# A change to a kernel

A Trainium2 kernel in raw Bass. Each change is traced through the code before it is run; then its result is given, and at the end why.

## The inputs

From the reference program:

~~~python
kernel_name = 'mk_xattn_ffn_d1_seqx_r4_6dcad5'
~~~

The reference program's inputs, by name, type and shape:

~~~text
x: float32 [4, 512, 512]
ctx_512: float32 [4, 512, 128]
L0_xattn_W0: float32 [8, 128, 64]
L0_xattn_a_self0: float32 [8, 64]
L0_xattn_a_neigh0: float32 [8, 64]
L0_xattn_b0: float32 [8, 64]
L0_xattn_W1: float32 [8, 512, 64]
L0_xattn_a_self1: float32 [8, 64]
L0_xattn_a_neigh1: float32 [8, 64]
L0_xattn_b1: float32 [8, 64]
L0_ffn_router_w: float32 [32, 512]
L0_ffn_e_bias: float32 [32]
L0_ffn_W_gate: float32 [32, 512, 256]
L0_ffn_W_up: float32 [32, 512, 256]
L0_ffn_W_down: float32 [32, 256, 512]
L0_ffn_shared_gate: float32 [512, 512]
L0_ffn_shared_up: float32 [512, 512]
L0_ffn_shared_down: float32 [512, 512]
~~~

## The kernel

This version passes the check below. Parts that the changes do not touch are left out, as marked.

~~~python
import concourse.bass as bass
from concourse import mybir
from contextlib import ExitStack
GRAPHS, SEQ, D = 4, 512, 512
P = 128
TPG = SEQ // P
TILES = GRAPHS * TPG
TOKENS = GRAPHS * SEQ
F_IN, HEADS, F_OUT = 128, 8, 64
F_HID = HEADS * F_OUT
KC = D // P
EXPERTS, GROUPS, GSIZE, TOP_GROUPS, TOP_K = 32, 8, 4, 3, 4
INNER = 256
IC = INNER // P
CAP = 80
ROW = D + EXPERTS
SCALE = 2.5
# ... lines 18 to 31 stand in the diff
LOGIT_FACTOR = 4.1
ROUNDING = 160000.0
def xattn_moe(nc, x, ctx_in, W0, a_self0, a_neigh0, b0, W1, a_self1, a_neigh1, b1,
              router_w, e_bias, W_gate, W_up, W_down, shared_gate, shared_up, shared_down, out):
    f32, u32, f32r = mybir.dt.float32, mybir.dt.uint32, mybir.dt.float32r
    ALU = mybir.AluOpType
# ... lines 38 to 40 left out
    out_rows = out.rearrange("g s d -> (g s) d")
    ctx_rows = ctx_in.rearrange("g s f -> (g s) f")
    idx_dram = [nc.dram_tensor(f"idx_dram{g}", (SEQ, 1), u32).ap() for g in range(GRAPHS)]
    rows_dram = nc.dram_tensor("rows_dram", (TOKENS, ROW), f32).ap()
    att_dram = [nc.dram_tensor(f"att_dram{g}", (SEQ + 1, D), f32).ap() for g in range(GRAPHS)]
    es = ExitStack()
    with es:
        def sb(name, shape, dt=f32):
            return es.enter_context(nc.sbuf_tensor(name, shape, dt))
        def sem(name):
            return es.enter_context(nc.semaphore(name))
        def over(name, shape, at, dt=f32):
            return nc.alloc_sbuf_tensor_at(name, shape, dt, offset=at)
# ... lines 54 to 61 left out
        at_gT = nc.sbuf_base
        gT = sb("gT", [P, 2, KC, D], f32r)
        uT = sb("uT", [P, 2, KC, D], f32r)
        at_dT = nc.sbuf_base
        dT = sb("dT", [P, 2, KC, D], f32r)
        at_ring = nc.sbuf_base
        ring = sb("ring", [P, 3, 3072])
        at_w = nc.sbuf_base
        wts = sb("wts", [P, 2, KC + 1, F_HID], f32r)
        at_hT = nc.sbuf_base
# ... lines 72 to 74 left out
        sg = sb("sg", [P, 2, SEQ])
        at_xn = nc.sbuf_base
        xn = sb("xn", [P, TPG, D])
        xn_odd = over("xn_odd", [P, TPG, D], at_ring)
        xns = [xn, xn_odd, xn, xn_odd]
        w_raw = over("w_raw", [P, KC + 1, F_HID], at_w + 4 * (KC + 1) * F_HID)
        w1_raw = over("w1_raw", [P, HEADS, KC, F_OUT], at_w + 4 * (KC + 1) * F_HID)
        w1_low_parts = over("w1_low_parts", [P, HEADS, KC, F_OUT], at_w + 4 * (KC + 1) * F_HID, f32r)
# ... lines 83 to 91 left out
        b1raw = over("b1raw", [P, F_HID], at_hT + 4 * 6 * SEQ)
# ... lines 93 to 99 left out
        h1T = [over(f"h1T{i}", [P, 2, KC, SEQ], at_ring + 4 * 2 * KC * SEQ * i, f32r) for i in range(2)]
        ctxT = [over(f"ctxT{i}", [P, 2, SEQ], at, f32r) for i, at in
                enumerate((at_ring + 4 * 4 * KC * SEQ, at_xn + 4 * 2 * D))]
        nb = over("nb", [P, 2, SEQ], at_hT)
        eb = over("eb", [P, 2, SEQ], at_hT + 4 * 2 * SEQ)
        tb = over("tb", [P, 2, SEQ], at_hT + 4 * 4 * SEQ)
        e2 = over("e2", [P, 2, SEQ], at_hT + 4 * 6 * SEQ)
        f2 = over("f2", [P, TPG, SEQ], at_th)
        absw = over("absw", [P, KC + 1, F_HID], at_dT, f32r)
# ... lines 109 to 112 left out
        normed_high_low = [over(f"normed{i}", [P, 2 * 2 * KC * SEQ], at, f32r) for i, at in enumerate((at_room, at_xs))]
# ... lines 114 to 116 left out
        ob = room[:, 0:TPG * D].rearrange("p (t d) -> p t d", t=TPG)
# ... lines 118 to 123 left out
        minus_one = sb("minus_one", [P, 1])
# ... lines 125 to 132 left out
        tok = sb("tok", [CAP, EXPERTS], u32)
        PAIR = 2 * TPG
        at = [0]
        def in_w(name, parts, *dims, dt=f32):
# ... lines 137 to 140 left out
            return over(name, [parts, *dims], at_w + at[0] - n, dt)
        rth = in_w("rth", P, GRAPHS, TPG, EXPERTS)
        S = in_w("S", P, PAIR, EXPERTS)
# ... lines 144 to 146 left out
        rgm = in_w("rgm", P, PAIR, 8)
        den = in_w("den", P, PAIR)
        sel = in_w("sel", P, TILES, EXPERTS)
        wd = in_w("wd", P, TILES, EXPERTS)
        kk1 = in_w("kk1", P, CAP)
        kk = in_w("kk", EXPERTS, CAP)
# ... lines 153 to 166 stand in the diff
        ld_sh = [sem(f"ld_sh{i}") for i in range(4)]
        ld_w0, ld_b0, ld_w1, ld_b1 = sem("ld_w0"), sem("ld_b0"), sem("ld_w1"), sem("ld_b1")
        ld_eb, ld_chk = sem("ld_eb"), sem("ld_chk")
        ld_gate_up = [sem(f"ld_gate_up{i}") for i in range(RING)]
        ld_down = [sem(f"ld_down{i}") for i in range(RING)]
        consts, ones_ready, ones_stored = sem("consts"), sem("ones_ready"), sem("ones_stored")
        top_done, idx_done, idxg_ready = sem("top_done"), sem("idx_done"), sem("idxg_ready")
        idx_stored = [sem(f"idx_stored{g}") for g in range(GRAPHS)]
        idx2_ready = [sem(f"idx2_ready{g}") for g in range(GRAPHS)]
# ... lines 176 to 182 left out
        x1_ready = [sem(f"x1_ready{g}") for g in range(GRAPHS)]
        dve = sem("dve")
        bn_done = sem("bn_done")
        ve_ready, pow_ready, ln_ready, xn_ready = sem("ve_ready"), sem("pow_ready"), sem("ln_ready"), sem("xn_ready")
        rows_x = [[sem(f"rows_x{i}{t}") for t in range(TPG)] for i in range(2)]
        rows_w = sem("rows_w")
        r_full, r_act, sel_ready, wd_ready = sem("r_full"), sem("r_act"), sem("sel_ready"), sem("wd_ready")
        x1_stored = [sem(f"x1_stored{g}") for g in range(GRAPHS)]
# ... lines 191 to 198 stand in the diff
        groups = ("T0", "T1", "W00", "W01", "T2", "T3", "CS", "W02", "RW", "BN1", "W03", "BN2", "W10", "W11", "W12",
                  "W13", "W20", "W21", "X0", "X1", "X2", "X3", "W22", "W23", "X4", "X5", "X6", "X7", "X8", "X9",
                  "X10", "X11", "L0", "L1", "X12", "X13", "X14", "X15", "L2", "L3", "SEL", "MERGE", "TOK", "EXP")
        GROUP = {step: i for i, step in enumerate(groups)}
        QUIET = 14
        split_groups = [GROUP[f"T{g}"] for g in range(GRAPHS)] + [GROUP[f"W{i}{c}"] for i in range(3) for c in range(KC)]
        split_groups += [GROUP["RW"]] + [GROUP[f"X{n}"] for n in range(TILES)]
        low_no = {n: i for i, n in enumerate(sorted(split_groups))}
# ... lines 207 to 232 stand in the diff
            return bank[6 + use_no[u] % 2]
        def out_read(u):
            kind, n = u
            if kind == "B":
# ... lines 237 to 244 stand in the diff
            return ring_at[e % RING][:, 1024:2048].rearrange("p (c i) -> p c i", c=KC)
        def ring_down(e):
            return ring_at[e % RING][:, 2048:3072].rearrange("p (c d) -> p c d", c=IC)
        arow = sb("arow", [P, 2, 2, KC])
        sums = sb("sums", [P, 2, KC])
# ... lines 250 to 300 left out
        def slow_sync(sp):
            stores = 0
            sp.wait_ge(tp_free, QUIET)
            sp.wait_ge(tp_low, sum(n < QUIET for n in low_no))
            sp.wait_ge(l1_full, TILES)
            with sp.Fori(0, TILES) as i:
                sp.dma_start(g_x, x_rows[bass.ds(i * P, P), :]).then_inc(g_load, 16)
                held(sp, g_dve, i * DVE_M + DVE_M)
                sp.dma_start(mask_dram[bass.ds(i * P, P), :], g_e).then_inc(g_store, 16)
                held(sp, g_store, i * 16 + 16)
            dve, stores, act = TILES * DVE_M, TILES * 16, 0
            for layer in range(2):
# ... lines 313 to 318 left out
                with sp.Fori(0, TILES) as i:
                    src = ctx_rows if layer == 0 else hid_dram[0]
                    sp.dma_start(g_x[:, 0:src.shape[1]], src[bass.ds(i * P, P), :]).then_inc(g_load, 16)
                    held(sp, g_act, i * ACT_F + (act + ACT_F))
                    sp.dma_start(sn_dram[:, bass.ds(i * P, P)], g_snT).then_inc(g_store, 16)
                    sp.dma_start(feat_dram[bass.ds(i * P, P), :], g_feat).then_inc(g_store, 16)
                    held(sp, g_store, i * 32 + (stores + 32))
                act, dve, stores = act + TILES * ACT_F, dve + TILES * DVE_F, stores + TILES * 32
                with sp.Fori(0, GRAPHS) as g:
                    with sp.Fori(0, TPG) as t:
                        with sp.Fori(0, HEADS) as h:
                            i = g * (TPG * HEADS) + t * HEADS + h
                            rows = g * SEQ + t * P
                            sp.dma_start(g_mask, mask_dram[bass.ds(rows, P), :]).then_inc(g_load, 16)
                            sp.dma_start(g_neigh, sn_dram[bass.ds(h + HEADS, 1), bass.ds(g * SEQ, SEQ)]
                                         .to_broadcast([P, SEQ])).then_inc(g_load, 16)
                            sp.dma_start(g_self, sn_dram[bass.ds(h, 1), bass.ds(rows, P)].rearrange("a p -> p a"),
                                         allow_slow_non_contiguous=True).then_inc(g_load, 16)
                            sp.dma_start(g_f, feat_dram[bass.ds(g * SEQ, SEQ), bass.ds(h * F_OUT, F_OUT)]
                                         .rearrange("(c p) o -> p c o", p=P)).then_inc(g_load, 16)
                            sp.dma_start(g_b, a_pair[layer][2][bass.ds(h, 1), :].to_broadcast([P, F_OUT])).then_inc(g_load, 16)
                            held(sp, g_dve, i * DVE_S + (dve + DVE_S))
                            sp.dma_start(hid_dram[layer][bass.ds(rows, P), bass.ds(h * F_OUT, F_OUT)], g_h).then_inc(g_store, 16)
# ... lines 342 to 346 left out
            sp.wait_ge(idxg_ready, GRAPHS)
            for g in range(GRAPHS):
# ... lines 349 to 353 left out
            for g in range(GRAPHS):
# ... lines 355 to 357 left out
        def slow_pool(pool):
# ... lines 359 to 361 left out
            for g in range(GRAPHS):
                pool.wait_ge(idx2_ready[g], 16 * TPG)
            pool.wait_ge(g_done, 1)
            pool.iota(ix2[:, :].rearrange("p (g t) -> p g t", g=GRAPHS), [[SEQ, GRAPHS], [1, TPG]], base=0,
                      channel_multiplier=TPG).then_inc(g_pool, 1)
            pool.wait_ge(g_pool, TILES + 1)
            for t in range(TILES):
                pool.indirect_dma_start(
                    out=xs[:, t, :], out_offset=None, in_=hid_dram[1],
                    in_offset=bass.IndirectOffsetOnAxis(ap=ix2[:, t:t + 1], axis=0),
                    compute_op=ALU.add).then_inc(g_added, 16)
# ... lines 373 to 375 left out
            for t in range(TPG * EARLY):
                pool.indirect_dma_start(
                    out=xs[:, t, :], out_offset=None, in_=att_dram[t // TPG],
                    in_offset=bass.IndirectOffsetOnAxis(ap=ix2[:, t:t + 1], axis=0),
                    compute_op=ALU.add).then_inc(g_added, 16)
            pool.wait_ge(g_added, 16 * (TILES + TPG * EARLY))
            pool.sem_inc(g_settled)
        def slow_vector(v):
# ... lines 384 to 386 left out
            with v.Fori(0, TILES) as i:
# ... lines 388 to 391 left out
                step(v.tensor_scalar(g_ve, g_mv[:, 1:2], EPS, None, ALU.add), n + 3)
# ... lines 393 to 395 left out
                step(v.tensor_scalar(g_r, g_r, -0.5, 1.5, ALU.mult, ALU.add), n + 6)
                step(v.tensor_tensor(g_r, g_r, g_r0, ALU.mult), n + 7)
                step(v.tensor_scalar(g_tmp, g_x, g_mv[:, 0:1], g_r, ALU.subtract, ALU.mult), n + 8)
                step(v.tensor_scalar(g_p, g_tmp, -1.0, 1.0, ALU.mult, ALU.add), n + 9)
                step(v.tensor_scalar(g_e, g_p, MASK, None, ALU.mult), n + 10)
            dve, loads, act, pe = TILES * DVE_M, TILES * 16, 0, 0
            for layer in range(2):
# ... lines 403 to 412 left out
                with v.Fori(0, S_ROUNDS) as i:
# ... lines 414 to 417 left out
                    step(v.tensor_tensor(g_e, g_p, g_mask, ALU.add), n + 2)
                    step(v.reduce_max(g_max, g_e, axis=AX.X), n + 3)
# ... lines 420 to 423 left out
                    step(v.scalar_tensor_tensor(g_z, bank[1][:, 0:F_OUT], g_sum, g_b, ALU.mult, ALU.add), n + 6)
                    v.wait_ge(g_act, i * ACT_S + (act + 4))
                    step(v.tensor_scalar(g_ez, g_ez, 1.0, -1.0, ALU.min, ALU.add), n + 7)
                    step(v.scalar_tensor_tensor(g_h, g_z, 0.0, g_ez, ALU.max, ALU.add), n + 8)
                dve, pe, act, loads = dve + S_ROUNDS * DVE_S, pe + S_ROUNDS * PE_S, act + S_ROUNDS * ACT_S, loads + S_ROUNDS * 80
            v.wait_ge(g_settled, 1)
        def slow_scalar(act_e):
            act, pe, dve, loads = 0, 0, TILES * DVE_M, TILES * 16
            for layer in range(2):
                kc = 1 if layer == 0 else KC
                with act_e.Fori(0, TILES) as i:
                    act_e.wait_ge(g_pe, i * PE_F + (pe + 1))
                    act_e.activation(g_xT[:, 0:kc, :], bank[0][:, 0:kc * P].rearrange("p (c n) -> p c n", c=kc), ACT.Copy).then_inc(g_act, 1)
                    act_e.wait_ge(g_pe, i * PE_F + (pe + 3))
                    act_e.activation(g_snT, bank[0][0:2 * HEADS, 0:P], ACT.Copy).then_inc(g_act, 1)
                dve, pe, act, loads = dve + TILES * DVE_F, pe + TILES * PE_F, act + TILES * ACT_F, loads + TILES * 16
                with act_e.Fori(0, S_ROUNDS) as i:
                    act_e.wait_ge(g_load, i * 80 + (loads + 80))
                    act_e.activation(g_e, g_neigh, ACT.Identity, bias=g_self).then_inc(g_act, 1)
                    act_e.wait_ge(g_dve, i * DVE_S + (dve + 4))
                    act_e.activation(g_tmp, g_e, ACT.Exp, bias=g_max, accum_out=g_sum).then_inc(g_act, 1)
                    act_e.wait_ge(g_pe, i * PE_S + (pe + 1))
                    act_e.activation(g_pT, bank[0][:, :], ACT.Copy).then_inc(g_act, 1)
# ... lines 447 to 449 left out
        def slow_tensor(pe_e):
            act, pe, dve, loads = 0, 0, TILES * DVE_M, TILES * 16
            pe_e.wait_ge(tp_free, QUIET)
            pe_e.wait_ge(tp_low, sum(n < QUIET for n in low_no))
# ... lines 454 to 488 left out
        def _(sp):
# ... lines 490 to 496 left out
            def store_x1(g):
                sp.wait_ge(x1_ready[g], 16 * TPG)
                sp.dma_start(out[g].rearrange("(p t) d -> p t d", p=P),
                             xs[:, TPG * g:TPG * g + TPG, :]).then_inc(x1_stored[g], 16)
# ... lines 501 to 505 left out
            def store_weights(g):
                sp.wait_ge(wd_ready, g // 2 + 1)
                sp.dma_start(rows_dram[SEQ * g:SEQ * g + SEQ, D:ROW].rearrange("(p t) e -> p t e", p=P),
                             wd[:, TPG * g:TPG * g + TPG, :]).then_inc(rows_w, 16)
            def load_out(g):
                if g:
                    sp.wait_ge(whole_stored[g - 1], 16)
                else:
                    sp.wait_ge(gu_full, hidden_no["S", KC - 1] + 1)
                sp.wait_ge(x1_stored[g], 16)
                sp.dma_start(ob, out[g].rearrange("(p t) d -> p t d", p=P)).then_inc(ld_out[g], 16)
            def store_whole(g):
                sp.wait_ge(d_ready, TPG * (g + 1))
                sp.dma_start(out[g].rearrange("(p t) d -> p t d", p=P), ob).then_inc(whole_stored[g], 16)
            def load_gate_up(e):
                sp.dma_start(ring_gate(e), W_gate[e].rearrange("(p c) i -> p c i", c=KC)).then_inc(ld_gate_up[e % RING], 16)
                sp.dma_start(ring_up(e), W_up[e].rearrange("(p c) i -> p c i", c=KC)).then_inc(ld_gate_up[e % RING], 16)
            def load_down(e):
                sp.dma_start(ring_down(e), W_down[e].rearrange("(c p) d -> p c d", p=P)).then_inc(ld_down[e % RING], 16)
# ... lines 525 to 532 left out
            for g in range(GRAPHS):
# ... lines 534 to 541 left out
            for i, a in enumerate((a_self0, a_neigh0, a_self1, a_neigh1)):
# ... lines 543 to 556 left out
            load_gate_up(1)
            load_down(1)
# ... lines 559 to 561 left out
            load_gate_up(2)
            load_down(2)
# ... lines 564 to 566 left out
            load_out(0)
            for n in range(3 * TPG, 4 * TPG):
                store_rows(n)
            sp.wait_ge(tp_full, GROUP["X15"] + 1)
            for t in range(TPG):
                sp.wait_ge(rows_x[1][t], 32)
            load_gate_up(0)
            load_down(0)
# ... lines 575 to 581 stand in the diff
                store_weights(g)
# ... lines 583 to 588 stand in the diff
                    load_gate_up(e)
                if e > RING:
                    sp.wait_ge(down_low, e - RING)
                    load_down(e - 1)
        @block.gpsimd
        def _(pool):
# ... lines 595 to 603 left out
            def index_twice(g):
                pool.wait_ge(idx_stored[g], 16)
                for t in range(TPG * g, TPG * g + TPG):
                    pool.indirect_dma_start(
                        out=ix2[:, t:t + 1], out_offset=None, in_=idx_dram[g],
                        in_offset=bass.IndirectOffsetOnAxis(ap=ixg[:, t:t + 1], axis=0)).then_inc(idx2_ready[g], 16)
            def add_attention(g):
                pool.wait_ge(idx2_ready[g], 16 * TPG)
                pool.wait_ge(ones_stored, 16 * GRAPHS)
# ... lines 613 to 615 left out
                for t in range(TPG * g, TPG * g + TPG):
                    pool.indirect_dma_start(
                        out=xs[:, t, :], out_offset=None, in_=att_dram[g],
                        in_offset=bass.IndirectOffsetOnAxis(ap=ix2[:, t:t + 1], axis=0),
                        compute_op=ALU.add).then_inc(x1_ready[g], 16)
# ... lines 621 to 628 left out
            def gather(e):
                if e >= XRING:
                    pool.wait_ge(*out_read(("Y", e - XRING)))
                pool.indirect_dma_start(
                    out=xg[e % XRING][:, :], out_offset=None, in_=rows_dram,
                    in_offset=bass.IndirectOffsetOnAxis(ap=tok[:, e:e + 1], axis=0)).then_inc(xg_ready[e % XRING], 16)
            def order_keys(g):
                pool.wait_ge(pow_ready, GRAPHS)
                pool.wait_ge(tp_full, GROUP["X11"] + 1)
                pool.wait_ge(rows_x[0][0], 32)
# ... lines 639 to 658 stand in the diff
            index_twice(0)
            add_attention(0)
            store_indices(1)
            store_indices(2)
            index_twice(1)
            index_twice(2)
# ... lines 665 to 674 left out
            power(3)
            for n in range(0, 4):
                order_keys(n)
            for t in range(TPG):
                pool.wait_ge(rows_x[0][t], 32)
# ... lines 680 to 694 stand in the diff
            act.wait_ge(b1_ready, 1)
            act.activation(warm[:, :], minus_one[0:1, :], ACT.Exp)
            def evac(n, dst, width=512, parts=P, shape=None, func=ACT.Copy):
                act.wait_ge(tp_full, n + 1)
                src = bank[n % 2][0:parts, 0:width]
# ... lines 700 to 706 left out
            def first_high():
                act.wait_ge(ld_w0, 16)
                act.activation(w0(HIGH), w_raw[:, KC, :], ACT.Copy).then_inc(w_high, 1)
            def second_high(c):
                act.wait_ge(ld_w1, 16)
                act.activation(w1(HIGH, c), w1_raw[:, :, c, :], ACT.Copy).then_inc(w_high, 1)
# ... lines 713 to 715 left out
            def column_sums_out():
                act.wait_ge(tp_full, GROUP["CS"] + 1)
                act.activation(sums[:, :, :], bank[GROUP["CS"] % 2][:, 0:4 * KC].rearrange("p (b n two) -> p b n two", b=2, two=2)[:, :, :, 0],
                               ACT.Copy).then_inc(tp_free, 1)
# ... lines 720 to 728 left out
            def below(n):
# ... lines 730 to 733 left out
                act.activation(nb[:, n % 2, :], bank[2 + c][:, :], ACT.Relu, bias=b0n[:, c:c + 1],
                               scale=-1.0).then_inc(n_ready, 1)
            def exponent(n):
# ... lines 737 to 739 left out
                act.activation(eb[:, n % 2, :], nb[:, n % 2, :], ACT.Exp, scale=-1.0).then_inc(e_ready, 1)
            def hidden_high(n):
# ... lines 742 to 745 left out
                act.activation(h1T[g % 2][:, HIGH, c, :], tb[:, n % 2, :], ACT.Identity,
                               bias=minus_one[:, :]).then_inc(h1_high, 1)
            def second(n):
# ... lines 749 to 751 left out
                else:
                    act.wait_ge(b1_ready, 2)
                    act.wait_ge(ones_stored, 16 * GRAPHS)
                act.activation(e2[:, n % 2, :], out_bank(("B", n))[:, :], ACT.Exp, bias=minus_one[:, :]).then_inc(e2_ready, 1)
# ... lines 756 to 760 left out
            def normed(n):
# ... lines 762 to 771 left out
                act.activation(xns[g][:, t, :], xs[:, n, :], ACT.Identity, bias=nmr[:, n:n + 1],
                               scale=rstd[:, n:n + 1]).then_inc(xn_ready, 1)
            def rows_high(n):
                g, t = divmod(n, TPG)
                if g >= 2 and t == 0:
                    act.wait_ge(xn_ready, TPG * (2 * g - 2))
                    for b in range(2 * (g - 2), 2 * (g - 1)):
                        act.wait_ge(x1_stored[b], 16)
                evac(GROUP[f"X{n}"], xT(g, HIGH)[:, :, P * t:P * t + P], shape=KC)
            def logits(g):
# ... lines 782 to 784 left out
                else:
                    act.wait_ge(f2_stored[2 + g % 2], 16 * GRAPHS)
                act.activation(sg[0:EXPERTS, g % 2, :], out_bank(("R", g))[0:EXPERTS, :], ACT.Tanh, scale=0.5).then_inc(r_act, 1)
            def logits_out(g):
                evac(GROUP[f"L{g}"], rth[:, g, :, :], TPG * EXPERTS, shape=TPG)
            def silu(u):
                kind, n = u
                i = hidden_no[u]
                cols = SEQ if kind == "S" else 2 * CAP
                act.wait_ge(gu_full, i + 1)
                if i >= 2:
                    act.wait_ge(h_ready, i - 1)
                else:
                    act.wait_ge(f2_stored[i], 16 * GRAPHS)
                act.activation(th[:, i % 2, 0:cols], bank[2 + i % 2][:, 0:cols], ACT.Silu).then_inc(gu_act, 1)
            def shared_high(u):
                i, n = hidden_no[u], u[1]
                act.wait_ge(gu_free, i + 1)
                if n % KC == 0 and n:
                    act.wait_ge(y_full, output_no["D", n - 1] + 1)
                act.activation(hT[:, HIGH, n % KC, :], th[:, i % 2, :], ACT.Copy).then_inc(s_high, 1)
# ... lines 806 to 808 left out
            def merge_out():
                act.wait_ge(rows_x[0][2], 32)
                evac(GROUP["MERGE"], key2, GRAPHS * CAP, parts=EXPERTS)
            def tokens_out():
                evac(GROUP["TOK"], tok[:, :], EXPERTS, parts=CAP)
            def spread(e):
                if e >= 3:
                    act.wait_ge(gu_full, hidden_no["E", e - 3] + 1)
                evac(GROUP["EXP"] + e, xgT[:, e % 3, :, :], KC * CAP, shape=KC)
            def split_down(e):
                act.wait_ge(ld_down[e % RING], 16 * (e // RING + 1))
                if e:
                    act.wait_ge(y_full, output_no["Y", e - 1] + 1)
# ... lines 822 to 840 stand in the diff
            below(0)
            exponent(0)
            below(1)
            second_high(0)
            exponent(1)
# ... lines 846 to 955 left out
            silu(("S", 0))
            rows_high(4)
            rows_high(5)
            shared_high(("S", 0))
            silu(("S", 1))
            rows_high(6)
            rows_high(7)
            shared_high(("S", 1))
            for n in range(8, 12):
                normed(n)
            silu(("S", 2))
# ... lines 967 to 971 left out
            shared_high(("S", 2))
            silu(("S", 3))
# ... lines 974 to 976 left out
            shared_high(("S", 3))
# ... lines 978 to 981 left out
            silu(("S", 4))
# ... lines 983 to 989 left out
            shared_high(("S", 4))
            silu(("S", 5))
            shared_high(("S", 5))
            silu(("S", 6))
            shared_high(("S", 6))
            silu(("S", 7))
            shared_high(("S", 7))
            selection_out()
            silu(("S", 8))
            silu(("S", 9))
            merge_out()
            shared_high(("S", 8))
            shared_high(("S", 9))
            silu(("S", 10))
            shared_high(("S", 10))
            silu(("S", 11))
            shared_high(("S", 11))
            silu(("S", 12))
            tokens_out()
# ... lines 1009 to 1024 stand in the diff
            def link(ins):
                done[0] += 1
                ins.then_inc(dve, 1)
                v.wait_ge(dve, done[0])
            def low(n, part, shape=None, width=D):
# ... lines 1030 to 1055 left out
            def indices(g):
                v.wait_ge(idx_done, TPG * (g + 1))
                v.tensor_scalar(ixg[:, TPG * g:TPG * g + TPG], ix[:, TPG * g:TPG * g + TPG, 0], 0.0, None, ALU.add).then_inc(idxg_ready, 1)
            def above(n):
# ... lines 1060 to 1063 left out
                v.scalar_tensor_tensor(tb[:, n % 2, :], bank[2 + c][:, :], b0p[:, c:c + 1], eb[:, n % 2, :], ALU.add,
                                       ALU.max).then_inc(t_ready, 1)
            def hidden_low(n):
                g, c = divmod(n, KC)
                v.wait_ge(h1_high, n + 1)
                v.scalar_tensor_tensor(h1T[g % 2][:, LOW, c, :], tb[:, n % 2, :], -1.0,
                                       h1T[g % 2][:, HIGH, c, :].bitcast(f32), ALU.add, ALU.subtract).then_inc(h1_low, 1)
            def second(n):
# ... lines 1072 to 1074 left out
                v.scalar_tensor_tensor(f2[:, n % TPG, :], e2[:, n % 2, :], 1.0, out_bank(("B", n))[:, :], ALU.min,
                                       ALU.max).then_inc(f2_ready, 1)
            def prepare_bias():
                v.wait_ge(ld_b1, 32)
                v.tensor_scalar(b1row[0:1, :], b1raw[0:1, :], 1.0, None, ALU.add)
                link(v.tensor_scalar(b1raw[32:33, :], b1raw[32:33, :], 1.0, None, ALU.add))
                link(v.tensor_copy(b1row[32:33, :], b1raw[32:33, :]))
                v.tensor_tensor(b1row[32:33, :], b1raw[32:33, :], b1row[32:33, :].bitcast(f32), ALU.subtract).then_inc(b1_ready, 1)
            def largest_ctx(g):
                v.wait_ge(ld_ctx[g], 16)
                v.tensor_reduce(out=worst4[:, g:g + 1], in_=ctx_all[:, D * g:D * g + D], op=ALU.max, axis=AX.X,
                                apply_absolute_value=True).then_inc(worst4_ready, 1)
            def smallest_gap():
                v.wait_ge(sq_ready, TILES)
                link(v.tensor_scalar(msq[:, :], ssq[:, :], 1.001 / D, EPS, ALU.mult, ALU.add))
# ... lines 1090 to 1094 left out
                v.reduce_max(worst[:, 1:2], gap[:, :], axis=AX.X)
                v.wait_ge(worst4_ready, GRAPHS)
                v.reduce_max(worst[:, 0:1], worst4[:, :], axis=AX.X)
                v.tensor_reduce(out=worst[:, 2:3], in_=b0c[:, :], op=ALU.max, axis=AX.X, apply_absolute_value=True)
                v.wait_ge(tp_free, GROUP["CS"] + 1)
                v.reduce_max(worst[:, 3:4], sums[:, 0, :], axis=AX.X).then_inc(worst_ready, 1)
            def decide_weights():
# ... lines 1102 to 1104 left out
                link(v.tensor_tensor(prod[:, :, :], arow[:, :, 0, :], arow[:, :, 1, :], ALU.add))
                v.tensor_tensor(prod[:, :, :], prod[:, :, :], sums[:, :, :], ALU.mult).then_inc(prod_ready, 1)
            def decide():
                b = [bound[:, i:i + 1] for i in range(16)]
                v.wait_ge(tp_free, max(GROUP["BN1"], GROUP["BN2"]) + 1)
                v.reduce_max(bound[:, 2:4], weight_sums[:, :].rearrange("p (b n) -> p b n", b=2), axis=AX.X)
                link(v.reduce_max(bound[:, 4:8], row_maxima.rearrange("p (b n) -> p b n", b=4), axis=AX.X))
                v.tensor_tensor(b[8], b[4], b[2], ALU.mult)
                link(v.scalar_tensor_tensor(b[12], b[7], b[4], b[6], ALU.mult, ALU.add))
                link(v.scalar_tensor_tensor(b[13], b[12], 1.0, b[3], ALU.add, ALU.mult))
                link(v.tensor_tensor(b[9], b[8], b[13], ALU.max))
                link(v.tensor_scalar(b[10], b[9], LOGIT_FACTOR, ROUNDING, ALU.mult, ALU.add))
                link(v.tensor_tensor(b[14], b[10], b[10], ALU.mult))
                link(v.scalar_tensor_tensor(b[11], b[14], MASK ** -2, b[5], ALU.mult, ALU.add))
# ... lines 1119 to 1122 left out
            def variances(g):
# ... lines 1124 to 1128 left out
                v.tensor_scalar(ve[:, s], mv[:, s, 1], EPS, None, ALU.add).then_inc(ve_ready, 1)
            def scales(g):
# ... lines 1131 to 1135 left out
                link(v.tensor_scalar(nt1[:, s], nt1[:, s], -0.5, 1.5, ALU.mult, ALU.add))
# ... lines 1137 to 1139 left out
            def route_steps(pair):
# ... lines 1141 to 1148 left out
                link(v.tensor_scalar(S[:, :, :], rth[:, 2 * pair:2 * pair + 2, :, :].rearrange("p g t e -> p (g t) e"), 0.5, 0.5, ALU.mult, ALU.add))
                yield
                link(v.tensor_tensor(SB[:, :, 0:EXPERTS], S[:, :, :], ebr[:, :].unsqueeze(1).to_broadcast([P, PAIR, EXPERTS]), ALU.add))
# ... lines 1152 to 1165 left out
                link(v.tensor_tensor(GP[:, :, 0:GROUPS], top, m, ALU.add))
# ... lines 1167 to 1203 left out
            def gated(u):
                kind, n = u
                i = hidden_no[u]
                v.wait_ge(gu_act, i + 1)
                cols, up = (SEQ, bank[4 + i % 2][:, :]) if kind == "S" else (2 * CAP, bank[2 + i % 2][:, 2 * CAP:4 * CAP])
                h = th[:, i % 2, 0:cols]
                v.tensor_tensor(h, h, up, ALU.mult).then_inc(gu_free, 1)
            def split(u, high=True):
                kind, n = u
                i = hidden_no[u]
                if kind == "S":
                    cols = SEQ
                    if n % KC == 0 and n:
                        v.wait_ge(y_full, output_no["D", n - 1] + 1)
                    parts = [hT[:, h, n % KC, :] for h in (HIGH, LOW)]
                else:
                    cols = 2 * CAP
                    parts = [ehT[:, n % 2, h, :] for h in (HIGH, LOW)]
                    if n >= 2:
                        v.wait_ge(y_full, output_no["Y", n - 2] + 1)
                h = th[:, i % 2, 0:cols]
                if high:
                    v.wait_ge(gu_free, i + 1)
                    link(v.tensor_copy(parts[HIGH], h))
                else:
                    v.wait_ge(s_high, n + 1)
                v.tensor_tensor(parts[LOW], h, parts[HIGH].bitcast(f32), ALU.subtract).then_inc(h_ready, 1)
            def whole(n):
                g, t = divmod(n, TPG)
                v.wait_ge(y_full, output_no["D", n] + 1)
                v.wait_ge(ld_out[g], 16)
                v.scalar_tensor_tensor(ob[:, t, :], out_bank(("D", n))[:, :], -1.0, ob[:, t, :], ALU.add,
                                       ALU.add).then_inc(d_ready, 1)
# ... lines 1237 to 1252 left out
            def first_keys():
                v.wait_ge(tp_free, GROUP["SEL"] + 1)
                v.wait_ge(consts, 3 + GRAPHS)
# ... lines 1256 to 1272 left out
            v.tensor_scalar(b0p[:, :], b0c[:, :], 1.0, None, ALU.add).then_inc(b0_ready, 1)
# ... lines 1274 to 1395 left out
            gated(("S", 0))
# ... lines 1397 to 1399 left out
            split(("S", 0), high=False)
            gated(("S", 1))
# ... lines 1402 to 1404 left out
            split(("S", 1), high=False)
# ... lines 1406 to 1409 left out
            gated(("S", 2))
# ... lines 1411 to 1414 left out
            split(("S", 2), high=False)
            variances(3)
            scales(3)
            gated(("S", 3))
            some(routes[0], 2)
            split(("S", 3), high=False)
# ... lines 1421 to 1426 left out
            gated(("S", 4))
            some(routes[0], 1)
            whole(0)
# ... lines 1430 to 1432 left out
            whole(1)
            some(routes[0], 99)
            some(routes[1], 2)
            split(("S", 4), high=False)
            whole(2)
            some(routes[1], 1)
            some(routes[1], 3)
            whole(3)
            some(routes[1], 4)
            gated(("S", 5))
            some(routes[1], 1)
            split(("S", 5), high=False)
            some(routes[1], 2)
            gated(("S", 6))
            some(routes[1], 99)
            split(("S", 6), high=False)
            gated(("S", 7))
            split(("S", 7), high=False)
# ... lines 1451 to 1453 left out
            gated(("S", 8))
            take(key, kk1[:, :], 4)
            whole(4)
            for n in range(5, 9):
                take(key, kk1[:, :], n)
            gated(("S", 9))
            take(key, kk1[:, :], 9)
            whole(5)
            whole(6)
            for n in range(0, 3):
                take(key2, kk[:, :], n)
            whole(7)
            take(key2, kk[:, :], 3)
            split(("S", 8), high=False)
            take(key2, kk[:, :], 4)
            split(("S", 9), high=False)
            take(key2, kk[:, :], 5)
            take(key2, kk[:, :], 6)
            gated(("S", 10))
            take(key2, kk[:, :], 7)
            split(("S", 10), high=False)
# ... lines 1475 to 1477 left out
            gated(("S", 11))
            split(("S", 11), high=False)
            gated(("S", 12))
            whole(8)
            low_down(0)
            whole(9)
# ... lines 1484 to 1489 stand in the diff
                    split(u)
                elif u[0] == "Y" and u[1] + 1 < EXPERTS:
                    low_down(u[1] + 1)
        @block.tensor
        def _(pe):
# ... lines 1495 to 1509 left out
            def out_free(u):
                if use_no[u] >= 2:
                    pe.wait_ge(*out_read(out_uses[use_no[u] - 2]))
# ... lines 1513 to 1553 left out
            def second_layer(n):
# ... lines 1555 to 1562 left out
                b = out_bank(("B", n))
# ... lines 1564 to 1573 left out
            def router(g):
                pe.wait_ge(tp_low, max(low_no[GROUP[f"X{TPG * g + TPG - 1}"]], low_no[GROUP["RW"]]) + 1)
                out_free(("R", g))
                b = out_bank(("R", g))
# ... lines 1578 to 1581 left out
            def logits_out(g):
                pe.wait_ge(r_act, g + 1)
                group(GROUP[f"L{g}"], [(lambda b, t=t: b[:, EXPERTS * t:EXPERTS * t + EXPERTS],
                                        sg[0:EXPERTS, g % 2, P * t:P * t + P]) for t in range(TPG)])
            def shared_hidden(n):
                i = hidden_no["S", n]
                g, part = n // KC, n % KC
                if i >= 2:
                    pe.wait_ge(gu_free, i - 1)
                if part == 0:
                    pe.wait_ge(tp_low, low_no[GROUP[f"X{TPG * g + TPG - 1}"]] + 1)
                if n == 0:
                    pe.wait_ge(t_ready, TILES)
                    pe.wait_ge(tp_low, max(low_no[GROUP["W03"]], low_no[GROUP["W13"]]) + 1)
                for b, w in ((2, gT), (4, uT)):
                    for c in range(KC):
                        last = product(bank[b + i % 2][:, :], lambda h: w[:, h, c, P * part:P * part + P],
                                       lambda h: xT(g, h)[:, c, :], start=(c == 0), stop=(c == KC - 1))
                last.then_inc(gu_full, 1)
            def expert_hidden(e):
                i = hidden_no["E", e]
# ... lines 1603 to 1605 left out
                pe.wait_ge(ld_gate_up[e % RING], 32 * (e // RING + 1))
                for j, w in enumerate((ring_gate(e), ring_up(e))):
                    for k in range(IC):
                        at = CAP * (IC * j + k)
                        for c in range(KC):
                            last = pe.matmul(bank[2 + i % 2][:, at:at + CAP], w[:, c, P * k:P * k + P],
                                             xgT[:, e % 3, c, :], start=(c == 0), stop=(c == KC - 1))
                last.then_inc(gu_full, 1)
            def shared_out(n):
                g, t = n // TPG, n % TPG
                pe.wait_ge(h_ready, hidden_no["S", KC * g + KC - 1] + 1)
                if n == 0:
                    pe.wait_ge(tp_low, low_no[GROUP["W23"]] + 1)
                out_free(("D", n))
                b = out_bank(("D", n))
                for c in range(KC):
                    last = product(b[:, :], lambda h: hT[:, h, c, P * t:P * t + P],
                                   lambda h: dT[:, h, c, :], start=(c == 0), stop=(c == KC - 1))
                last.then_inc(y_full, 1)
            def expert_out(e):
                pe.wait_ge(h_ready, hidden_no["E", e] + 1)
                pe.wait_ge(down_low, e + 1)
                out_free(("Y", e))
                b = out_bank(("Y", e))
                for k in range(IC):
                    last = product(b[0:CAP, :], lambda h: ehT[:, e % 2, h, CAP * k:CAP * k + CAP],
                                   lambda h: down[:, h, k, :], start=(k == 0), stop=(k == IC - 1))
                last.then_inc(y_full, 1)
            def spread(e):
                pe.wait_ge(xg_ready[e % XRING], 16 * (e // XRING + 1))
                group(GROUP["EXP"] + e, [(lambda b, c=c: b[:, CAP * c:CAP * c + CAP], xg[e % XRING][:, c:D:KC])
                                         for c in range(KC)])
            def selected():
# ... lines 1639 to 1641 left out
                for g in range(GRAPHS):
# ... lines 1643 to 1647 left out
            def merged():
# ... lines 1649 to 1652 left out
                for g in range(GRAPHS):
                    last = pe.matmul(b[0:EXPERTS, CAP * g:CAP * g + CAP], ident[:, EXPERTS * g:EXPERTS * g + EXPERTS],
                                     kk1[:, :], start=True, stop=True)
                last.then_inc(tp_full, 1)
            def tokens():
                pe.wait_ge(tok_ready, 1)
                group(GROUP["TOK"], [(lambda b: b[0:CAP, 0:EXPERTS], tokf[:, :])])
# ... lines 1660 to 1712 left out
            shared_hidden(0)
            rows_in(4)
            rows_in(5)
            shared_hidden(1)
            rows_in(6)
            rows_in(7)
            shared_hidden(2)
# ... lines 1720 to 1724 left out
            shared_hidden(3)
# ... lines 1726 to 1728 left out
            shared_hidden(4)
            rows_in(12)
            rows_in(13)
            shared_out(0)
            rows_in(14)
            rows_in(15)
            shared_out(1)
            logits_out(2)
            router(3)
            shared_out(2)
            logits_out(3)
            shared_out(3)
            for n in range(5, 8):
                shared_hidden(n)
            selected()
            shared_hidden(8)
            shared_out(4)
            shared_hidden(9)
            shared_out(5)
            shared_out(6)
            merged()
            shared_out(7)
            for n in range(10, 13):
                shared_hidden(n)
# ... lines 1753 to 1760 stand in the diff
                    spread(n + 1)
                {"S": shared_hidden, "E": expert_hidden, "D": shared_out, "Y": expert_out}[kind](n)
_INS = ['x', 'ctx_512', 'L0_xattn_W0', 'L0_xattn_a_self0', 'L0_xattn_a_neigh0', 'L0_xattn_b0', 'L0_xattn_W1',
        'L0_xattn_a_self1', 'L0_xattn_a_neigh1', 'L0_xattn_b1', 'L0_ffn_router_w', 'L0_ffn_e_bias',
        'L0_ffn_W_gate', 'L0_ffn_W_up', 'L0_ffn_W_down', 'L0_ffn_shared_gate', 'L0_ffn_shared_up',
        'L0_ffn_shared_down']
_OUTS = [((GRAPHS, SEQ, D), 'float32')]
def kernel(**inputs):
# ... lines 1769 to 1774 left out
    for name in _INS:
        a = _np.ascontiguousarray(inputs[name])
        arrays[f"in_{name}_dram"] = a
        args.append(nc.dram_tensor(f"in_{name}_dram", a.shape, _mybir.dt.from_np(a.dtype), kind="ExternalInput").ap())
    for i, (shape, dtype) in enumerate(_OUTS):
        dt = _mybir.dt.from_np(_np.dtype(dtype))
        args.append(nc.dram_tensor(f"out_{i}_dram", shape, dt, kind="ExternalOutput").ap())
# ... lines 1782 to 1784 left out
~~~

## The check

Each version is built for the chip and then run in the instruction-level simulator with its race detector on. The run must end, and the outputs must be finite and agree with the reference within bounds. A version can fail by a data race, a semaphore race, a deadlock, NaN or inf, wrong values, a read of memory that it has not written, or a refusal by the build. The simulator fills memory that was never written with NaN and refuses most reads of bytes that still belong to an earlier tile.

## Change 1, to the kernel above

~~~diff
--- before.py
+++ after.py
@@ -18,14 +18,11 @@
 EPS = 1e-5
 MASK = -1e10
 SLOPE = 0.2
-RING = 5
-XRING = 6
-AHEAD = 6
+RING = 7
+XRING = 10
 WARM = 16
 EARLY, STORED = 2, 10
-WHOLE = 3
-SPREAD = 20
-EYS = 2
+EYS = 8
 ROUNDS = CAP // 8
 RETIRED = -1.0
 PAD, TAKEN = -3.0e38, -2.0e38
@@ -153,14 +150,15 @@
         kt = in_w("kt", EXPERTS, CAP)
         tokf = in_w("tokf", EXPERTS, CAP)
         down = over("down", [P, 2, IC, D], at_w, f32r)
-        xg = [over(f"xg{i}", [CAP, ROW], at_w + 4 * (2 * IC * D + ROW * i)) for i in range(XRING - 1)]
-        xg.append(over(f"xg{XRING - 1}", [CAP, ROW], at_xn + 4 * (3 * KC * CAP + 2 * 2 * 2 * CAP)))
+        xg = [over(f"xg{i}", [CAP, ROW], at_w + 4 * (2 * IC * D + ROW * i)) for i in range(5)]
+        xg.append(over("xg5", [CAP, ROW], at_xn + 4 * (3 * KC * CAP + 2 * 2 * 2 * CAP)))
+        xg += [over(f"xg{i}", [CAP, ROW], at_dT + 4 * ROW * (i - 6)) for i in range(6, XRING)]
         key = xn[:, 0, :]
         selT = xn[:, 1, :]
         key2 = xn[0:EXPERTS, 2, 0:GRAPHS * CAP]
         xgT = over("xgT", [P, 3, KC, CAP], at_xn)
         ehT = over("ehT", [P, 2, 2, 2 * CAP], at_xn + 4 * 3 * KC * CAP, f32r)
-        ey = sg[0:CAP, :, :]
+        ey = over("ey", [CAP, EYS, D], at_hT)
         bank = [es.enter_context(nc.psum_tensor(f"bank{i}", [P, 512], f32)) for i in range(8)]
         ld_x = [sem(f"ld_x{g}") for g in range(GRAPHS)]
         ld_ctx = [sem(f"ld_ctx{g}") for g in range(GRAPHS)]
@@ -191,8 +189,8 @@
         gu_free, down_high, down_low = sem("gu_free"), sem("down_high"), sem("down_low")
         gu_full, gu_act, s_high, h_ready = sem("gu_full"), sem("gu_act"), sem("s_high"), sem("h_ready")
         y_full, y_ready, d_ready = sem("y_full"), sem("y_ready"), sem("d_ready")
-        ld_out = [sem(f"ld_out{g}") for g in range(WHOLE)]
-        whole_stored = [sem(f"whole_stored{g}") for g in range(WHOLE)]
+        ld_out = [sem(f"ld_out{g}") for g in range(GRAPHS)]
+        whole_stored = [sem(f"whole_stored{g}") for g in range(GRAPHS)]
         kk1_ready, tok_ready = sem("kk1_ready"), sem("tok_ready")
         xg_ready = [sem(f"xg_ready{i}") for i in range(XRING)]
         added = sem("added")
@@ -207,26 +205,18 @@
         steps = []
         for kind, first, end in (("B", 0, 16), ("R", 0, 1), ("S", 0, 3), ("R", 1, 2), ("S", 3, 4), ("R", 2, 3),
                                  ("S", 4, 5), ("D", 0, 2), ("R", 3, 4), ("D", 2, 4), ("S", 5, 9), ("D", 4, 5),
-                                 ("S", 9, 10), ("D", 5, 8), ("S", 10, 13), ("D", 8, 12)):
+                                 ("S", 9, 10), ("D", 5, 8), ("S", 10, 13), ("D", 8, 12),
+                                 ("S", 13, 16), ("D", 12, 16)):
             steps += [(kind, n) for n in range(first, end)]
-        shared_rest = [("S", n) for n in range(13, 16)] + [("D", n) for n in range(12, 16)]
-        weight = {"S": 2, "D": 1}
-        total, spent = sum(weight[k] for k, n in shared_rest), 0
         mixed_part = []
         for e in range(EXPERTS):
             mixed_part.append(("E", e))
-            while shared_rest and spent + weight[shared_rest[0][0]] <= total * (e + 1) / SPREAD:
-                spent += weight[shared_rest[0][0]]
-                mixed_part.append(shared_rest.pop(0))
             if e:
                 mixed_part.append(("Y", e - 1))
-        mixed_part += shared_rest + [("Y", EXPERTS - 1)]
+        mixed_part.append(("Y", EXPERTS - 1))
         units = [u for u in steps if u[0] in "SD"] + mixed_part
         hidden_no = {u: i for i, u in enumerate(u for u in units if u[0] in "SE")}
         output_no = {u: i for i, u in enumerate(u for u in units if u[0] in "DY")}
-        taken_no = {u: i for i, u in enumerate(u for u in output_no if u[0] == "Y" or u[1] >= TPG * WHOLE)}
-        adds = [u for u in units if u[0] == "Y" or u[0] == "D" and u[1] >= TPG * WHOLE and u[1] % TPG == TPG - 1]
-        add_no = {u: i for i, u in enumerate(adds)}
         out_uses = [u for u in steps + mixed_part if u[0] in "BRDY"]
         use_no = {u: i for i, u in enumerate(out_uses)}
         def out_bank(u):
@@ -237,8 +227,9 @@
                 return f2_ready, n + 1
             if kind == "R":
                 return r_act, n + 1
-            return (y_ready, taken_no[u] + 1) if u in taken_no else (d_ready, n + 1)
+            return (y_ready if kind == "Y" else d_ready), n + 1
         ring_at = [ring[:, i, :] for i in range(3)] + [room[:, 2048 + 3072 * i:2048 + 3072 * (i + 1)] for i in range(2)]
+        ring_at += [over(f"ring{i}", [P, 3072], at_gT + 4 * 2 * KC * D * (i - 5)) for i in range(5, RING)]
         def ring_gate(e):
             return ring_at[e % RING][:, 0:1024].rearrange("p (c i) -> p c i", c=KC)
         def ring_up(e):
@@ -575,7 +566,7 @@
             store_whole(0)
             load_out(1)
             sp.wait_ge(gu_full, hidden_no["S", 2 * KC - 1] + 1)
-            for e in range(3, RING):
+            for e in (3, 4):
                 load_gate_up(e)
                 load_down(e)
             for g in range(GRAPHS):
@@ -583,6 +574,12 @@
             store_whole(1)
             load_out(2)
             store_whole(2)
+            load_out(3)
+            sp.wait_ge(gu_full, hidden_no["S", TILES - 1] + 1)
+            for e in range(5, RING):
+                load_gate_up(e)
+                load_down(e)
+            store_whole(3)
             for e in range(RING, EXPERTS + 1):
                 if e < EXPERTS:
                     sp.wait_ge(gu_full, hidden_no["E", e - RING] + 1)
@@ -639,20 +636,13 @@
                 pool.iota(key[EXPERTS * g:EXPERTS * g + EXPERTS, :].rearrange("e (t p) -> e t p", t=TPG),
                           [[-1, TPG], [-TPG, P]], base=TOKENS - SEQ * g, channel_multiplier=0,
                           allow_small_or_imprecise_dtypes=True).then_inc(consts, 1)
-            def add(u):
-                kind, n = u
-                pool.wait_ge(*out_read(u))
-                if add_no[u]:
-                    pool.wait_ge(added, 16 * add_no[u])
-                if kind == "D":
-                    g = n // TPG
-                    pool.wait_ge(x1_stored[g], 16)
-                    pool.dma_start(out[g].rearrange("(p t) d -> p t d", p=P), ob,
-                                   accum_op=ALU.add).then_inc(added, 16)
-                else:
-                    pool.indirect_dma_start(
-                        out=out_rows, out_offset=bass.IndirectOffsetOnAxis(ap=tok[:, n:n + 1], axis=0),
-                        in_=ey[:, n % EYS, :], in_offset=None, compute_op=ALU.add).then_inc(added, 16)
+            def add(e):
+                pool.wait_ge(*out_read(("Y", e)))
+                if e:
+                    pool.wait_ge(added, 16 * e)
+                pool.indirect_dma_start(
+                    out=out_rows, out_offset=bass.IndirectOffsetOnAxis(ap=tok[:, e:e + 1], axis=0),
+                    in_=ey[:, e % EYS, :], in_offset=None, compute_op=ALU.add).then_inc(added, 16)
             for n in range(0, 4):
                 second_low(n)
             store_indices(0)
@@ -680,15 +670,18 @@
                 pool.wait_ge(rows_x[1][t], 32)
             pool.wait_ge(rows_w, 16 * GRAPHS)
             pool.wait_ge(tp_free, GROUP["TOK"] + 1)
-            for e in range(AHEAD):
+            for e in range(6):
                 gather(e)
-            for g in range(WHOLE):
+            pool.wait_ge(y_full, output_no["D", TILES - 1] + 1)
+            for e in range(6, XRING):
+                gather(e)
+            for g in range(GRAPHS):
                 pool.wait_ge(whole_stored[g], 16)
-            for u in adds:
-                if u[0] == "Y" and u[1] + AHEAD < EXPERTS:
-                    gather(u[1] + AHEAD)
-                add(u)
-            pool.wait_ge(added, 16 * len(adds))
+            for e in range(EXPERTS):
+                add(e)
+                if e + XRING < EXPERTS:
+                    gather(e + XRING)
+            pool.wait_ge(added, 16 * EXPERTS)
         @block.scalar
         def _(act):
             act.dma_start(b0c[:, :], b0.rearrange("h o -> (h o)").rearrange("(p c) -> p c", c=KC)).then_inc(ld_b0, 16)
@@ -822,19 +815,12 @@
                 else:
                     act.wait_ge(rows_w, 16 * GRAPHS)
                 act.activation(down[:, HIGH, :, :], ring_down(e), ACT.Copy).then_inc(down_high, 1)
-            def output(u):
-                kind, n = u
-                act.wait_ge(y_full, output_no[u] + 1)
-                if kind == "D":
-                    g = n // TPG
-                    act.wait_ge(whole_stored[g - 1], 16)
-                    act.activation(ob[:, n % TPG, :], out_bank(u)[:, :], ACT.Identity,
-                                   bias=minus_one[:, :]).then_inc(y_ready, 1)
-                else:
-                    if n >= EYS:
-                        act.wait_ge(added, 16 * (add_no["Y", n - EYS] + 1))
-                    act.activation(ey[:, n % EYS, :], out_bank(u)[0:CAP, :], ACT.Copy,
-                                   scale=xg[n % XRING][:, D + n:D + n + 1]).then_inc(y_ready, 1)
+            def output(e):
+                act.wait_ge(y_full, output_no["Y", e] + 1)
+                if e >= EYS:
+                    act.wait_ge(added, 16 * (e - EYS + 1))
+                act.activation(ey[:, e % EYS, :], out_bank(("Y", e))[0:CAP, :], ACT.Copy,
+                               scale=xg[e % XRING][:, D + e:D + e + 1]).then_inc(y_ready, 1)
             first_high()
             ctx_high(0)
             ctx_high(1)
@@ -1009,16 +995,19 @@
             split_down(0)
             spread(0)
             shared_high(("S", 12))
+            for n in range(13, 16):
+                silu(("S", n))
+                shared_high(("S", n))
             for u in mixed_part:
-                kind, n = u
-                if kind == "Y" and n + 1 < EXPERTS:
-                    split_down(n + 1)
-                if kind in "SE":
-                    if kind == "E" and n + 1 < EXPERTS:
-                        spread(n + 1)
+                kind, e = u
+                if kind == "E":
+                    if e + 1 < EXPERTS:
+                        spread(e + 1)
                     silu(u)
                 else:
-                    output(u)
+                    if e + 1 < EXPERTS:
+                        split_down(e + 1)
+                    output(e)
         @block.vector
         def _(v):
             done = [0]
@@ -1484,6 +1473,11 @@
             whole(10)
             split(("S", 12), high=False)
             whole(11)
+            for n in range(13, 16):
+                gated(("S", n))
+                split(("S", n), high=False)
+            for n in range(12, 16):
+                whole(n)
             for u in mixed_part:
                 if u[0] in "SE":
                     gated(u)
@@ -1753,8 +1747,12 @@
             tokens()
             for n in range(8, 11):
                 shared_out(n)
+            shared_out(11)
+            for n in range(13, 16):
+                shared_hidden(n)
             spread(0)
-            shared_out(11)
+            for n in range(12, 16):
+                shared_out(n)
             for u in mixed_part:
                 kind, n = u
                 if kind == "E" and n + 1 < EXPERTS:
~~~

### Trace

1. The diff, hunk by hunk:
 - Constants: RING 5→7, XRING 6→10, EYS 2→8. AHEAD, WHOLE and SPREAD go.
 - Buffers: xg6..9 over dT; ey moves from sg to hT.
 - Semaphores: ld_out and whole_stored grow to 4.
 - Schedule lists: S13..15 and D12..15 move from mixed_part to steps; taken_no and add_no go; out_read keys on kind.
 - Ring slots 5 and 6 go over gT and uT.
 - Sync: load_out(3), loads for e=5,6, store_whole(3).
 - Pool: add(e) serves experts only; the gathers are rearranged.
 - Scalar: output(e); S13..15 follow shared_high(12).
 - Vector: gated/split 13..15 and whole 12..15 come before the mixed loop.
 - Tensor: shared_out(11), shared_hidden 13..15, spread(0), shared_out 12..15.

2. Numbering. units takes S and D from steps and then mixed_part. So hidden_no["S",n]=n for 0..15 and hidden_no["E",e]=16+e. output_no["D",n]=n and output_no["Y",e]=16+e.

3. Do ring slots 5 and 6 overwrite live weights? gT takes 4*2*4*512 = 16384 bytes, and uT follows it. Slot 5 starts at at_gT and slot 6 at at_gT+16384, each 12288 bytes long. The loads follow `sp.wait_ge(gu_full, hidden_no["S", TILES - 1] + 1)`, that is gu_full ≥ 16, given by the last matmul of shared_hidden(15). The Trainium skill (TensorE) states that matmuls complete in program order, so the readers of gT and uT have finished. Closed.

4. xg6..9 take 4*544*4 = 8704 bytes of dT's 16384. The gathers of e=6..9 follow `y_full` ≥ 16, after the last read of dT by D15. For e≥10, gather(e) waits y_ready ≥ e-9, which output(e-10) raises after reading its scale from that slot. That output had itself waited on y_full, later in Tensor order than the spread that read the slot. Closed.

5. ey takes 8*512*4 = 16384 bytes at at_hT. The overlays put e2 at at_hT+4*6*SEQ with 2*SEQ words, which ends at 16384 as well. output(0) waits y_full ≥ 17, past D15's reads of hT. The slot e%8 is reused after added ≥ 16*(e-7), and Pool waits for added ≥ 16*e before each add(e), so the count is not met by a later add. Closed.

6. ob for graph 3: load_out(3) waits whole_stored[2] and x1_stored[3]; whole(12) waits ld_out[3]; store_whole(3) waits d_ready ≥ 16. Pool waits for all four whole_stored before add(0). No unordered write to out appears.

7. Now the order on the engines around spread(0). Tensor after change: `shared_out(11)`, then `shared_hidden(13)`, (14), (15), then `spread(0)`. Scalar: silu(S12), tokens_out(), split_down(0), `spread(0)`, shared_high(S12), then `silu(("S", n))` for n=13. Can Tensor get past three shared_hidden calls while Scalar stands at spread(0)?

8. shared_hidden has `if i >= 2: pe.wait_ge(gu_free, i - 1)`.
 - i=13 needs gu_free ≥ 12, given by gated(S11). Met.
 - i=14 needs gu_free ≥ 13, given by gated(S12), which waits gu_act ≥ 13 from silu(S12). That silu stands before spread(0) on Scalar. Met.
 - i=15 needs gu_free ≥ 14. The fourteenth increment is gated(S13).

9. gated(S13) does `v.wait_ge(gu_act, i + 1)`, gu_act ≥ 14. The fourteenth increment is silu(S13), and that stands on Scalar behind `spread(0)`.

10. Scalar's spread(0) is `evac(GROUP["EXP"] + e, ...)`, with `act.wait_ge(tp_full, n + 1)`. EXP is the last of the 44 names, index 43, so tp_full ≥ 44 is needed. Each group raises it once, and group EXP+0 is Tensor's `group(GROUP["EXP"] + e, ...)` in its spread(0), which is issued after shared_hidden(15).

11. Could something else break the ring? Increments are one per item: gu_free in gated, gu_act in silu. Vector has a second block on the same ring: before gated(S13) it runs `split(("S", 12), high=False)`, which waits s_high ≥ 13 from shared_high(S12), also behind Scalar's spread(0). The Trainium skill (PSUM) gives the Scalar and Vector queues as strict FIFO, and on TensorE only the weight loads move ahead, so a transpose group cannot pass the stalled wait. An earlier tp_full surplus would need an extra group, and the numbering by `n + 1` leaves no room for one.

12. Did the old order avoid it? The old Tensor list had spread(0) before shared_out(11) and before mixed_part, where S13 first appears. So tp_full 44 came before any shared_hidden(13..15). The change moves it behind them, and the Scalar list keeps its spread(0) ahead of silu(S13).

13. Weighing. Ring, xg, ey and ob reuse close by their waits. The cycle is fixed by queue order and counts: Tensor at shared_hidden(15) waits gu_free 14; Vector waits for Scalar's s_high 13, then gu_act 14; Scalar waits tp_full 44; Tensor would give that only after shared_hidden(15). It is met on every schedule, before any expert output. The forecast is that the run stops with these three engines waiting on one another.

Verdict before the run: it deadlocks (chance of passing: 3 in 100).

### Result

The version deadlocked.

~~~text
DeadlockException: Deadlock detected!
simulate(): machine quiescent with 42 timeline(s) still parked — deadlock:
  core 0 I-1005: parked on SemWait { wait: SyncWait { sync_type: semaphore, id: 201, ant_name: Some("y_full"), wait_mode: sem_ge_imm, wait_value: Some(16), wait_reg: None }, receive_overhead_ns: 8 }
  core 0 I-1867: parked on SemWait { wait: SyncWait { sync_type: semaphore, id: 146, ant_name: Some("tp_full"), wait_mode: sem_ge_imm, wait_value: Some(44), wait_reg: None }, receive_overhead_ns: 8 }
  core 0 I-3306: parked on SemWait { wait: SyncWait { sync_type: semaphore, id: 199, ant_name: Some("s_high"), wait_mode: sem_ge_imm, wait_value: Some(13), wait_reg: None }, receive_overhead_ns: 7 }
  core 0 I-4988: parked on SemWait { wait: SyncWait { sync_type: semaphore, id: 194, ant_name: Some("gu_free"), wait_mode: sem_ge_imm, wait_value: Some(14), wait_reg: None }, receive_overhead_ns: 29 }
[cut]
~~~

## Trying a fix

Steps 7 to 10 found this fault. I-4988 waits `gu_free` 14, I-3306 `s_high` 13, I-1867 `tp_full` 44; I-1005 waits `y_full` 16, behind them. Tensor's `spread(0)` must precede `shared_hidden(15)`; its old place also serves Scalar's unchanged order. No other printed place repeats it.

~~~diff
--- before.py
+++ after.py
@@ -1748,8 +1748,8 @@
             for n in range(8, 11):
                 shared_out(n)
+            spread(0)
             shared_out(11)
             for n in range(13, 16):
                 shared_hidden(n)
-            spread(0)
             for n in range(12, 16):
                 shared_out(n)
~~~

Scalar now gets `tp_full` 44 before Tensor needs `gu_free` 14, and `shared_out(11)` supplies the `y_full` 12 that `shared_high(("S", 12))` waits for. The first gather needs nothing from S13 to S15. Output order, banks and counts stay the same. The risk left is a race or overlap in the enlarged rings that the deadlock hid; the printed waits appear to cover each reuse, though some layout lines are left out. Chance of passing: 87 in 100.

The patched version passed the check.

The run confirms that the forecast's order completes and that the enlarged rings pass the check; the patched version was not run on a chip. The patch cures the fault. It gives up the change's queueing of S13 to S15 ahead of Tensor's wait for the first gather. "must precede `shared_hidden(15)`" holds only for Scalar's present order: by the printed waits, Scalar's `spread(0)` behind its loop over 13 to 15 is another mend.

## Why change 1 failed

The rule is in the code's queue order and counts: a wait cannot be met by a call that stands behind that same wait, in its own queue or through the waits of other engines. The Trainium skill's PSUM page adds that Scalar and Vector queues are strict FIFO and matmuls keep program order, so a chip would hang too (not run). Before the change, Tensor's early `spread(0)` protected these lines.

The trace in hindsight. The forecast was right. Steps 8 to 11 decided it, and they hold. The message shows Vector parked at its `s_high` wait, so it had not yet reached the `gu_act` 14 wait of step 9, as step 11 foresaw. The patched version leaves the reuses closed in steps 3 to 6 as they were, and the check found nothing in them. No second fault showed. Step 10 takes one `tp_full` per group although part of the Tensor code is left out; the parked wait for 44 agrees with it.

To carry over. When a call is moved in one engine's list past calls that wait on other engines, or past calls that other engines wait for, as with the two-slot ring here, check its partner's place in every other engine's list: write out each wait value and which call gives it. Here the consumer of `tp_full` stayed ahead of the calls that free the ring.
